# A change to a kernel

A Trainium2 kernel in raw Bass. Each change is traced through the code before it is run; then its result is given, and at the end why.

## The inputs

From the reference program:

~~~python
kernel_name = 'mk_decoder_postln_d1_seqx_r8_4bc967'
~~~

The reference program's inputs, by name, type and shape:

~~~text
x: float32 [32, 64, 512]
ctx_4096: float32 [32, 64, 512]
L0_xattn_Wq: float32 [512, 64]
L0_xattn_Wk: float32 [512, 64]
L0_xattn_Wv: float32 [512, 64]
L0_xattn_Wo: float32 [64, 512]
L0_xattn_bo: float32 [64]
L0_xattn_g: float32 [1, 64, 1]
L0_ffn_w_gate: float32 [1376, 512]
L0_ffn_w_up: float32 [1376, 512]
L0_ffn_w_down: float32 [512, 1376]
~~~

## The kernel

This version passes the check below. Parts that the changes do not touch are left out, as marked.

~~~python
import itertools
import math
from contextlib import ExitStack
import concourse.bass as bass
from concourse import mybir
from concourse.bass import ds
ALU = mybir.AluOpType
ACT = mybir.ActivationFunctionType
F32 = mybir.dt.float32
BF16 = mybir.dt.bfloat16
FP8 = mybir.dt.float8e4
I32 = mybir.dt.int32
X = mybir.AxisListType.X
P = 128
class Chain:
# ... lines 16 to 18 left out
    def link(self, ins, alone=False):
        self.count = self.count + 1
        ins.then_inc(self.sem, 1)
        if alone:
            self.wait_alone(self.eng, self.sem, self.before_loop + self.count)
        else:
            self.eng.wait_ge(self.sem, self.before_loop + self.count)
# ... lines 26 to 34 left out
def decoder_kernel(nc, x, ctx_in, Wq, Wk, Wv, Wo, bo, g, w_gate, w_up, w_down, out):
    B, C, L = x.shape
    HID, DIM = Wq.shape
    DH = DIM
    HEADS = HID // DH
    FFN = w_gate.shape[0]
    GRP = 32
    T = B * C // P
    NJ = HID // P
    NT = L // P
    KT = L // P
# ... lines 46 to 50 left out
    SCALE = float(DH) ** -0.5
    TINY = 2.0 ** math.floor(math.log2(1e-30))
    LG = L // 4
    CL = 8
    CHUNKS = LG // CL
    with ExitStack() as stack:
        def sb(name, shape, dt=F32):
            return stack.enter_context(nc.sbuf_tensor(name, shape, dt))
        def sem(name):
            return stack.enter_context(nc.semaphore(name))
        bank = [stack.enter_context(nc.psum_tensor(f"bank{i}", [P, 512], F32)) for i in range(8)]
        xt = sb("xt", [P, T, L])
        ident = sb("ident", [P, P])
        ident_bf = sb("ident_bf", [P, P], BF16)
        wg_area = sb("wg_area", [P, KT * FFN // 2])
        wgT = wg_area[:].bitcast(BF16).rearrange("p (k f) -> p k f", k=KT)
        wuT = sb("wuT", [P, KT, FFN], BF16)
# ... lines 68 to 74 stand in the diff
        st6 = sb("st6", [P, 6])
        mv = sb("mv", [P, 2])
        carrier = sb("carrier", [1, 16], I32)
        eps_tile = sb("eps_tile", [P, 1])
        vare = sb("vare", [P, 1])
        rstd = sb("rstd", [P, 1])
        AREA = 29264
        big = sb("big", [P, AREA])
        off = 0
        def cut(n):
            nonlocal off
            off += n
            assert off <= AREA
            return big[:, off - n:off]
# ... lines 89 to 104 left out
        wqn = wg_area[:, 0:NJ * 3 * C].rearrange("p (t c) -> p t c", t=NJ)
        wkn = wg_area[:, NJ * 3 * C:NJ * 6 * C].rearrange("p (t c) -> p t c", t=NJ)
        wvn = wg_area[:, NJ * 6 * C:NJ * 7 * C].rearrange("p (t c) -> p t c", t=NJ)
        won = wg_area[0:C, NJ * 7 * C:NJ * 7 * C + HID]
        woT = wg_area[:, NJ * 7 * C + HID:NJ * 8 * C + HID].rearrange("p (t c) -> p t c", t=NJ)
        off = 0
        EK = cut(2 * NJ * L).rearrange("p (b j n) -> p b j n", b=2, j=NJ)
        EQ = cut(2 * NT * HID).rearrange("p (b i h) -> p b i h", b=2, i=NT)
        ET = cut(NT * HID).rearrange("p (i h) -> p i h", i=NT)
        PTs = cut(NJ * L).rearrange("p (j n) -> p j n", j=NJ)
# ... lines 115 to 121 stand in the diff
        qmax = cut(2 * NT * HEADS).rearrange("p (b i h) -> p b i h", b=2, i=NT)
# ... lines 123 to 129 stand in the diff
        off = 0
        hs = cut(FFN)
        hh = cut(FFN)
        hy = cut(FFN)
        h8 = cut(FFN // 4).bitcast(FP8)
        hq = cut(FFN // 2).bitcast(BF16)
        hqT = cut(FT * P // 2).bitcast(BF16).rearrange("p (f t) -> p f t", f=FT)
        xy = cut(L)
        x8 = cut(L // 4).bitcast(FP8)
# ... lines 139 to 172 left out
        s.x1_ready = sem("x1_ready")
        s.x1s_ready = sem("x1s_ready")
        s.ctx_loaded = sem("ctx_loaded")
        s.klog_ready = sem("klog_ready")
        s.qlog_ready = sem("qlog_ready")
        s.k_max_ready = sem("k_max_ready")
        s.k_exp_done = sem("k_exp_done")
        s.q_shifted = sem("q_shifted")
        s.q_exp_done = sem("q_exp_done")
        s.q_rec_ready = sem("q_rec_ready")
        s.p_ready = sem("p_ready")
        s.ctxT_ready = sem("ctxT_ready")
        s.ctxT_copied = sem("ctxT_copied")
        s.kT_ready = sem("kT_ready")
        s.kT_copied = sem("kT_copied")
        s.at_ready = sem("at_ready")
        s.at_copied = sem("at_copied")
        s.gt_ready = sem("gt_ready")
        s.gt_copied = sem("gt_copied")
        s.pqT_ready = sem("pqT_ready")
        s.pqT_copied = sem("pqT_copied")
        s.y_ready = sem("y_ready")
        s.y_biased = sem("y_biased")
        s.y_squared = sem("y_squared")
        s.y_ss = sem("y_ss")
        s.y_normed = sem("y_normed")
        s.yT_ready = sem("yT_ready")
        s.x2_added = sem("x2_added")
        s.x2_ready = sem("x2_ready")
# ... lines 202 to 219 left out
        ctx_tok = ctx_in.rearrange("(t b) c l -> t (b c) l", b=2)
        out_tok = out.rearrange("(t b) c l -> t (b c) l", b=2)
        DN = L // P
        GU = 2 * FT
        ITEMS = DN + GU
        EARLY = 6
        carriers = itertools.cycle(range(16))
        def wait_alone(dve, semaphore, value):
            dve.wait_ge(semaphore, value)
            if not isinstance(value, int):
                k = next(carriers)
                dve.memset(carrier[:, k:k + 1], 0)
        def groups(a):
            return a.rearrange("p (g k) -> p g k", k=GRP)
        def spread(a, n):
            return a.unsqueeze(2).to_broadcast([a.shape[0], n, GRP])
        block = stack.enter_context(nc.Block())
        @block.sync
        def _(sp):
            sp.dma_start(wqn[:, :, C:2 * C], Wq.rearrange("(t p) c -> p t c", p=P)).then_inc(s.small_loaded, 16)
            sp.dma_start(wkn[:, :, C:2 * C], Wk.rearrange("(t p) c -> p t c", p=P)).then_inc(s.small_loaded, 16)
            sp.dma_start(wvn, Wv.rearrange("(t p) c -> p t c", p=P)).then_inc(s.small_loaded, 16)
            sp.dma_start(won, Wo).then_inc(s.small_loaded, 16)
            sp.dma_start(bo_all[:], bo.rearrange("(a c) -> a c", a=1).to_broadcast([P, C])).then_inc(s.small_loaded, 16)
            for h in range(2):
                sp.dma_start(g8[C * h:C * h + C, :], g.rearrange("a c b -> (a c) b")).then_inc(s.small_loaded, 16)
            def load_w(slot, src):
                rows, cols = src.shape
                sp.dma_start(wst[0:rows, slot, 0:cols], src).then_inc(s.w_loaded[slot], 16)
# ... lines 249 to 255 left out
            sp.dma_start(xt[:], x_tok).then_inc(s.xt_loaded, 16)
# ... lines 257 to 259 left out
            with sp.Fori(0, FT - 1) as i:
                for w, src in enumerate((w_gate, w_up)):
                    sp.wait_ge(s.w_quantized, 2 * i + w + DN - 1)
                    load_w(w, src[ds(i * P, P), :])
            for w, src in enumerate((w_gate, w_up)):
                sp.wait_ge(s.w_quantized, ITEMS - 3 + w)
                load_w(w, src[(FT - 1) * P:FFN, :])
            sp.dma_start(ctxs, ctx_tok[0]).then_inc(s.ctx_loaded, 16)
            with sp.Fori(1, T) as t:
                sp.wait_ge(s.klog_ready, 8 * t)
                sp.wait_ge(s.ctxT_ready, t)
                sp.dma_start(ctxs, ctx_tok[t]).then_inc(s.ctx_loaded, 16)
# ... lines 272 to 276 left out
        def _(pool):
            ch = Chain(pool, s.pool_chain, wait_alone)
            ch.link(pool.memset(ident[:], 0.0))
            ch.link(pool.affine_select(out=ident[:], in_=ident[:], compare_op=ALU.not_equal, fill=1.0, base=0,
                                       pattern=[[-1, P]], channel_multiplier=1))
            pool.tensor_copy(ident_bf[:], ident[:]).then_inc(s.consts, 1)
# ... lines 283 to 291 left out
            def shift_w(q, slot, rows, cols):
                pool.wait_ge(s.w_scaled, q + 1)
                src = groups(wst[0:rows, slot, 0:cols])
                pool.tensor_tensor(src, src, spread(q_inv[0:rows, slot, 0:cols // GRP], cols // GRP),
# ... lines 296 to 307 left out
            for c in range(2):
                copy_q(c, c, True)
            with pool.Fori(1, CHUNKS // 2) as i:
                for k in range(2):
                    shift_w(2 * i + k + DN + EARLY - 2, k, P, L)
                    copy_q(2 * i + k, k)
            for w in range(2):
                shift_w(ITEMS - 2 + w, w, FR, L)
            def ln_rsqrt(n):
# ... lines 317 to 326 stand in the diff
                    e = EQ[:, par, i].rearrange("p (h d) -> p h d", d=DH)
                    r = qsum[:, par, HEADS * i:HEADS * (i + 1)].unsqueeze(2).to_broadcast([P, HEADS, DH])
                    pool.tensor_tensor(e, e, r, ALU.mult).then_inc(s.p_ready, 1)
            def norm_y(b, par):
                y = Ysb[:, :, C * par:C * par + C]
                pool.wait_ge(s.y_biased, b + 1)
                pool.tensor_tensor(Ysq, y, y, ALU.mult).then_inc(s.y_squared, 1)
# ... lines 334 to 356 stand in the diff
                pool.wait_ge(s.h_inv_ready, t + 1)
                pool.tensor_tensor(groups(hy), groups(hh), spread(hk[1], GH), ALU.mult).then_inc(s.hy_ready, 1)
            scale_h(0)
            with pool.Fori(1, T) as t:
                ch.enter(t - 1, 1)
                scale_h(t)
                ln_rsqrt(2 * T - 1 + t)
            ch.leave(T - 1)
            ln_rsqrt(3 * T - 1)
        @block.vector
        def _(dve):
            ch = Chain(dve, s.dve_chain, wait_alone)
            def group_scales(src, amax, inv, scale):
                ch.link(dve.tensor_reduce(amax, groups(src), X, ALU.max, apply_absolute_value=True))
                ch.link(dve.tensor_scalar(amax.bitcast(I32), amax.bitcast(I32), 0x7F800000, None, ALU.bitwise_and))
                ch.link(dve.tensor_scalar(scale, amax, TINY, 2.0 ** -7, ALU.max, ALU.mult))
                return dve.tensor_scalar(inv.bitcast(I32), scale.bitcast(I32), -1.0, float(254 << 23),
                                         ALU.mult, ALU.add)
            def to_fp8(o8, y):
                return dve.tensor_scalar(o8, y, 240.0, -240.0, ALU.min, ALU.max, saturate=False)
            def scale_w(q, slot, rows, cols, loaded):
                gr = cols // GRP
                dve.wait_ge(s.w_loaded[slot], loaded)
                group_scales(wst[0:rows, slot, 0:cols],
                             *(a[0:rows, slot, 0:gr] for a in (q_amax, q_inv, q_scale))).then_inc(s.w_scaled, 1)
            def quantize_w(q, slot, rows, cols, first=False):
                gr = cols // GRP
                wait_alone(dve, s.w_shifted, q + 1)
                ch.link(to_fp8(w8[0:rows, slot, 0:cols], wst[0:rows, slot, 0:cols]), alone=True)
                if not first:
                    wait_alone(dve, s.w_transposed, q - 1)
                dve.tensor_tensor(groups(wbf[0:rows, slot, 0:cols]), groups(w8[0:rows, slot, 0:cols]),
                                  spread(q_scale[0:rows, slot, 0:gr], gr), ALU.mult).then_inc(s.w_quantized, 1)
# ... lines 390 to 403 left out
            def shift_scores(c, k):
                dve.wait_ge(s.scores_ready, c + 1)
                scores = bank[k][:, 0:CL * B].rearrange("p (l m) -> p l m", m=B)
                ch.link(dve.tensor_reduce(s_max[:, k], scores, X, ALU.max))
                dve.tensor_tensor(sc[:, k], scores, s_max[:, k].unsqueeze(2).to_broadcast([P, CL, B]),
                                  ALU.subtract).then_inc(s.scores_shifted, 1)
            def probs(c, k, first=False):
                dve.wait_ge(s.exp_ready, c + 1)
                ch.link(dve.tensor_reduce(s_sum[:, k], sc[:, k], X, ALU.add))
                ch.link(dve.reciprocal(s_sum[:, k], s_sum[:, k]))
                ch.link(dve.tensor_tensor(sc[:, k], sc[:, k], s_sum[:, k].unsqueeze(2).to_broadcast([P, CL, B]),
# ... lines 415 to 419 left out
            def add_msg(c, k):
                for a in range(2):
                    dve.wait_ge(s.msg_ready, 2 * c + a + 1)
                    m = bank[4 + 2 * k + a][:].rearrange("p (l h tj) -> p h tj l", l=CL // 2, h=2)
                    for h in range(2):
                        rows = slice(C * h, C * h + C)
                        r = xt[rows].rearrange("p t (j l) -> p (t j) l", j=4)[:, :, ds(c * CL + a * (CL // 2), CL // 2)]
                        last = dve.scalar_tensor_tensor(out=r, in0=r, scalar=2.0, in1=m[rows, h],
                                                        op0=ALU.mult, op1=ALU.add)
# ... lines 429 to 433 left out
            def turn(i):
                for k in range(2):
                    c = 2 * i + k
                    h = c + EARLY - 2
                    shift_scores(c, k)
                    quantize_w(DN + h, k, P, L)
                    add_msg(c - 2, k)
                    probs(c, k)
                    last = isinstance(i, int) and k == 1
                    scale_w(DN + h + 1, 1 - k, FR if last else P, L, 16 * (DN // 2 + EARLY // 2) + 16 * i + 16 * k)
            with dve.Fori(1, CHUNKS // 2 - 1) as i:
                ch.enter(i - 1, 16)
                turn(i)
            ch.leave(CHUNKS // 2 - 2)
            turn(CHUNKS // 2 - 1)
            scale_w(ITEMS - 1, 1, FR, L, gu_loaded(GU - 1))
            add_msg(CHUNKS - 2, 0)
            quantize_w(ITEMS - 2, 0, FR, L)
# ... lines 452 to 526 stand in the diff
                ch.link(dve.tensor_tensor(groups(xy), groups(xt[:, t, :]), spread(xk[1], GX), ALU.mult), alone=True)
                ch.link(to_fp8(x8, xy), alone=True)
                if not isinstance(t, int):
                    wait_alone(dve, s.xqT_ready, t)
                dve.tensor_tensor(groups(xqb), groups(x8), spread(xk[2], GX), ALU.mult).then_inc(s.xq_ready, 1)
            def hidden(t):
                for c, (c0, w) in enumerate(CH):
                    dve.wait_ge(s.silu_ready, NC * t + c + 1)
                    if c == 0 and not isinstance(t, int):
# ... lines 536 to 540 left out
            def quantize_h(t):
                wait_alone(dve, s.hy_ready, t + 1)
                ch.link(to_fp8(h8, hy), alone=True)
                if not isinstance(t, int):
# ... lines 545 to 547 left out
            def result(t):
                dve.wait_ge(s.down_ready, t + 1)
                ch.link(dve.tensor_tensor(yo, xt[:, t, :], bank[7][:], ALU.add), alone=True)
                layernorm(2 * T + t, xo, yo, stored=16 * t).then_inc(s.out_ready, 1)
            quantize_x(0)
            hidden(0)
            with dve.Fori(1, T) as t:
                ch.enter(t - 1, 12)
# ... lines 556 to 559 left out
            ch.leave(T - 1)
# ... lines 561 to 563 left out
        def _(act):
            def copy(dst, src):
                return act.activation(dst, src, ACT.Copy)
            for w, dst in enumerate((WqT, WkT)):
                for par in range(2):
                    act.wait_ge(s.proj_transposed, 2 * w + par + 1)
                    copy(dst[:, par], bank[4 + 2 * w + par][:]).then_inc(s.proj_copied, 1)
            act.wait_ge(s.wo_transposed, 1)
# ... lines 572 to 578 stand in the diff
                src = bank[2 + w][:].bitcast(BF16)[:, 0:KT * P].rearrange("p (k r) -> p k r", k=KT)
                copy((wgT, wuT)[w][:, :, r0], src[:, :, 0:rows]).then_inc(s.w_copied, 1)
            def copy_down(q, w):
                act.wait_ge(s.w_transposed, q + 1)
                lo = bank[2 * w][:].bitcast(BF16).rearrange("p (f o) -> p f o", o=P)
                hi = bank[2 * w + 1][:].bitcast(BF16).rearrange("p (f o) -> p f o", o=P)
                o0 = slice(P * q, P * q + P)
                copy(wdT[:, 0:8, o0], lo)
                copy(wdT[:, 8:FT - 1, o0], hi[:, 0:FT - 9])
                copy(wdT[0:FR, FT - 1, o0], hi[0:FR, FT - 9]).then_inc(s.w_copied, 1)
            for q in range(DN):
                copy_down(q, q % 2)
            for h in range(EARLY):
                copy_gu(DN + h, h % 2, P, slice(h // 2 * P, h // 2 * P + P))
            act.wait_ge(s.consts, 9)
            act.wait_ge(s.x_loaded, 16 * 6)
            def copy_x(c, k):
                for h in range(2):
                    rows = slice(C * h, C * h + C)
                    src = x64[rows].rearrange("c n (j l) -> c n j l", j=2)[:, :, :, ds(c * CL, CL)]
                    last = copy(xs[rows, k, :, 2 * h:2 * h + 2].rearrange("c l j n -> c n j l"), src)
                last.then_inc(s.xs_ready, 1)
            def turn(i, copies=True):
                for k in range(2):
                    c = 2 * i + k
                    act.wait_ge(s.scores_shifted, c + 1)
                    act.activation(sc[:, k], sc[:, k], ACT.Exp, scale=float(C) ** -0.5).then_inc(s.exp_ready, 1)
                    if copies:
                        act.wait_ge(s.scores_ready, c + 1)
                        copy_x(c + 2, k)
                    late = not (isinstance(i, int) and i == 0)
                    if late:
                        copy_gu(c + DN + EARLY - 2, k, P, ds((i + EARLY // 2 - 1) * P, P))
                    act.wait_ge(s.pT_ready, c + 1)
                    if late:
                        act.wait_ge(s.msg_ready, 2 * c - 2)
                    for j in range(4):
                        rows = slice(B * j, B * j + B)
                        last = copy(pd[rows, k, :, :, :, j], pT[rows, k].rearrange("p l (t h) -> p l h t", h=2))
                    last.then_inc(s.pd_ready, 1)
            copy_x(0, 0)
            copy_x(1, 1)
            turn(0)
            with act.Fori(1, CHUNKS // 2 - 1) as i:
                turn(i)
# ... lines 624 to 673 stand in the diff
                for c, (c0, w) in enumerate(CH):
                    act.wait_ge(s.gu_ready, NC * t + c + 1)
                    if not isinstance(t, int):
                        act.wait_ge(s.h_ready, NC * t + c + 1 - NC)
                    act.activation(hs[:, c0:c0 + w], bank[1 + c][:, 0:w], ACT.Silu).then_inc(s.silu_ready, 1)
            def copy_h(t):
                act.wait_ge(s.hT_ready, 2 * t + 1)
                src = bank[0][:].bitcast(BF16).rearrange("p (f n) -> p f n", n=P)
                copy(hqT[:, 0:6], src[:, 0:6]).then_inc(s.hT_copied, 1)
                act.wait_ge(s.hT_ready, 2 * t + 2)
                copy(hqT[:, 6:FT - 1], src[:, 0:FT - 7])
                copy(hqT[0:FR, FT - 1], src[0:FR, FT - 7]).then_inc(s.hT_copied, 1)
# ... lines 686 to 691 left out
        def _(pe):
            pe.wait_ge(s.consts, 9)
            pe.wait_ge(s.small_loaded, 16 * 7)
            for w, src in enumerate((wqn, wkn)):
                for par in range(2):
                    for j in range(NJ):
                        last = pe.transpose(bank[4 + 2 * w + par][:, P * j:P * j + P],
                                            src[:, j, C - C * par:3 * C - C * par], ident[:])
                    last.then_inc(s.proj_transposed, 1)
            pe.wait_ge(s.proj_copied, 4)
            for j in range(NJ):
                last = pe.transpose(bank[4][:, C * j:C * j + C], won[:, P * j:P * j + P], ident[0:C, 0:C])
            last.then_inc(s.wo_transposed, 1)
            pe.wait_ge(s.wo_copied, 1)
# ... lines 706 to 712 stand in the diff
                pe.wait_ge(s.w_copied, q - 1)
                o = bank[2 + w][:].bitcast(BF16)
                for k in range(KT):
                    last = pe.transpose(o[:, P * k:P * k + rows], wbf[0:rows, w, P * k:P * k + P],
                                        ident_bf[0:rows, 0:rows])
                last.then_inc(s.w_transposed, 1)
            def transpose_down(q, w):
                pe.wait_ge(s.w_quantized, q + 1)
# ... lines 721 to 753 left out
            def turn(i, ahead=True):
                early = isinstance(i, int) and i == 0
                for k in range(2):
                    c = 2 * i + k
                    if ahead:
                        scores(c + 2, k)
                    if not early:
                        transpose_gu(c + DN + EARLY - 2, k, P)
                    messages(c, k, early)
            pe.wait_ge(s.b_copied, 2)
            for c in range(2):
                scores(c, c, True)
            turn(0)
            with pe.Fori(1, CHUNKS // 2 - 1) as i:
                turn(i)
            turn(CHUNKS // 2 - 1, False)
            for w in range(2):
# ... lines 771 to 833 stand in the diff
                    for j in range(NJ):
# ... lines 835 to 859 stand in the diff
                    pe.wait_ge(s.x2_ready, T)
                o = bank[0][:].bitcast(BF16)
                for k in range(KT):
                    last = pe.transpose(o[:, P * k:P * k + P], xqb[:, P * k:P * k + P], ident_bf[:])
                last.then_inc(s.xqT_ready, 1)
                pe.wait_ge(s.xqT_copied, t + 1)
                for c, (c0, w) in enumerate(CH):
                    if not isinstance(t, int):
# ... lines 868 to 872 left out
            def down(t, next_t):
# ... lines 874 to 884 left out
                if not (isinstance(t, int) and t == 0):
# ... lines 886 to 911 left out
~~~

## The check

Each version is built for the chip and then run in the instruction-level simulator with its race detector on. The run must end, and the outputs must be finite and agree with the reference within bounds. A version can fail by a data race, a semaphore race, a deadlock, NaN or inf, wrong values, a read of memory that it has not written, or a refusal by the build. The simulator fills memory that was never written with NaN and refuses most reads of bytes that still belong to an earlier tile. The race detector takes semaphore waits and drains, with what follows from them, as order. Queue order serves between TensorE's matmuls and transposes, except in the row-tile case below; on another engine it does not order a compute instruction's write after an earlier compute instruction's read, whatever the distance. It also counts as data races, when nothing orders them, two engines on one PSUM bank and 32-partition quadrant, reads included; two matmuls from different row tiles of one tiling mode into one bank and quadrant; and two Pool instructions in which different Q7 cores both read or both write the same 16 partitions, the cores being counted from each operand's start partition. A wait on an engine's compute instruction covers its earlier compute instructions. Most reads of SBUF or PSUM bytes last written under another tensor's name are refused, padding included.

## Change 1, to the kernel above

~~~diff
--- before.py
+++ after.py
@@ -68,7 +68,7 @@
         wdT = sb("wdT", [P, FT, L], BF16)
         WqT = sb("WqT", [P, 2, HID])
         WkT = sb("WkT", [P, 2, HID])
-        Bs = sb("Bs", [C, NJ, P])
+        Bs = sb("Bs", [P, NJ, P])
         bo_all = sb("bo_all", [P, C])
         g8 = sb("g8", [P, 1])
         minus_half = sb("minus_half", [P, 4])
@@ -115,7 +115,7 @@
         x1s = cut(L)
         ctxs = big[:, ctx_at:ctx_at + L]
         ctxT = cut(NT * P).rearrange("p (i c) -> p i c", i=NT)
-        ATs = cut(HID)[0:C, :]
+        ATs = cut(HID)
         GTs = cut(NJ * C).rearrange("p (j o) -> p j o", j=NJ)
         Ysb = cut(NT * P).rearrange("p (i o) -> p i o", i=NT)
         Ysq = cut(NT * C).rearrange("p (i o) -> p i o", i=NT)
@@ -123,7 +123,7 @@
         qsum = cut(2 * NT * HEADS).rearrange("p (b n) -> p b n", b=2)
         kneg = cut(2 * NJ).rearrange("p (b n) -> p b n", b=2)
         ksum = cut(2 * NJ).rearrange("p (b n) -> p b n", b=2)
-        krec = cut(NJ)
+        krec = cut(2 * NJ).rearrange("p (b n) -> p b n", b=2)
         yss = cut(NT)
         yrn = cut(NT)
         assert off <= ctx_at
@@ -317,10 +317,6 @@
                 pool.wait_ge(s.ln_var, n + 1)
                 ch.link(pool.tensor_tensor(vare[:], mv[:, 1:2], eps_tile[:], ALU.add))
                 pool.tensor_tensor(rstd[:], vare[:], minus_half[:, 0:1], ALU.pow).then_inc(s.ln_rstd, 1)
-            def ln1(t, n):
-                ln_rsqrt(n)
-                pool.wait_ge(s.x1_ready, t + 1)
-                pool.tensor_copy(x1s, xt[:, t, :]).then_inc(s.x1s_ready, 1)
             def norm_p(b, par):
                 pool.wait_ge(s.q_rec_ready, b + 1)
                 for i in range(NT):
@@ -334,23 +330,34 @@
                 pool.wait_ge(s.y_ss, b + 1)
                 ch.link(pool.tensor_tensor(yrn, yss, minus_half[:], ALU.pow))
                 pool.tensor_tensor(y, y, yrn.unsqueeze(2).to_broadcast([P, NT, C]), ALU.mult).then_inc(s.y_normed, 1)
-            ln1(0, 0)
+            def slot(b, par, t, front=True, y=True):
+                if y:
+                    norm_y(b - 1, 1 - par)
+                if par == 0:
+                    if front:
+                        if not (isinstance(t, int) and t == T - 1):
+                            ln_rsqrt(2 * t + 1)
+                    if y:
+                        ln_rsqrt(2 * t)
+                    if not (isinstance(t, int) and t == T - 1):
+                        pool.wait_ge(s.qlog_ready, 8 * t + 8)
+                        pool.wait_ge(s.x1_ready, t + 2)
+                        pool.tensor_copy(x1s, xt[:, t + 1, :]).then_inc(s.x1s_ready, 1)
+                if front:
+                    norm_p(b + 1, 1 - par)
+            ln_rsqrt(0)
+            pool.wait_ge(s.x1_ready, 1)
+            pool.tensor_copy(x1s, xt[:, 0, :]).then_inc(s.x1s_ready, 1)
             norm_p(0, 0)
-            def turn(t):
-                norm_p(2 * t + 1, 1)
-                norm_y(2 * t, 0)
-                pool.wait_ge(s.qlog_ready, 8 * t + 8)
-                ln1(t + 1, 2 * t + 1)
-                norm_p(2 * t + 2, 0)
-                norm_y(2 * t + 1, 1)
-                ln_rsqrt(2 * t + 2)
-            turn(0)
+            slot(0, 0, 0, y=False)
+            slot(1, 1, 0)
             with pool.Fori(1, T - 1) as t:
                 ch.enter(t - 1, 4)
-                turn(t)
+                slot(2 * t, 0, t)
+                slot(2 * t + 1, 1, t)
             ch.leave(T - 2)
-            norm_p(2 * T - 1, 1)
-            norm_y(2 * T - 2, 0)
+            slot(2 * T - 2, 0, T - 1)
+            slot(2 * T - 1, 1, T - 1, front=False)
             norm_y(2 * T - 1, 1)
             ln_rsqrt(2 * T - 1)
             def scale_h(t):
@@ -452,75 +459,111 @@
             quantize_w(ITEMS - 1, 1, FR, L)
             add_msg(CHUNKS - 1, 1)
             dve.wait_ge(s.msg_added, 2 * CHUNKS)
-            def layernorm(n, dst, src, stored=0):
+            def ln_stats(src):
                 ch.link(dve.bn_stats(st6[:], src), alone=True)
                 dve.bn_aggr(mv[:], st6[:]).then_inc(s.ln_var, 1)
+            def ln_apply(n, dst, src, stored=0):
                 if not isinstance(stored, int) or stored:
                     dve.wait_ge(s.out_stored, stored)
                 dve.wait_ge(s.ln_rstd, n + 1)
                 return dve.tensor_scalar(dst, src, mv[:, 0:1], rstd[:], ALU.subtract, ALU.mult)
-            def front(b, par):
-                def q_sum(i):
-                    dve.wait_ge(s.q_exp_done, 4 * b + i + 1)
-                    ch.link(dve.tensor_reduce(qsum[:, par, HEADS * i:HEADS * (i + 1)],
-                                              EQ[:, par, i].rearrange("p (h d) -> p h d", d=DH), X, ALU.add))
-                for i in range(4):
-                    dve.wait_ge(s.klog_ready, 4 * b + i + 1)
-                    dve.tensor_reduce(kneg[:, par, i:i + 1], bank[i % 2][:], X, ALU.max,
-                                      negate=True).then_inc(s.k_max_ready, 1)
-                    dve.wait_ge(s.qlog_ready, 4 * b + i + 1)
-                    q = bank[4 + i % 2][:].rearrange("p (h d) -> p h d", d=DH)
-                    ch.link(dve.tensor_reduce(qmax[:, par, i], q, X, ALU.max))
-                    if i == 0 and not (isinstance(b, int) and b < 2):
-                        dve.wait_ge(s.pqT_ready, 4 * b - 4)
-                    dve.tensor_tensor(EQ[:, par, i].rearrange("p (h d) -> p h d", d=DH), q,
-                                      qmax[:, par, i].unsqueeze(2).to_broadcast([P, HEADS, DH]),
-                                      ALU.subtract).then_inc(s.q_shifted, 1)
-                    if i:
-                        q_sum(i - 1)
-                q_sum(3)
+            def layernorm(n, dst, src, stored=0):
+                ln_stats(src)
+                return ln_apply(n, dst, src, stored)
+            def maxima(b, par, i):
+                dve.wait_ge(s.klog_ready, 4 * b + i + 1)
+                dve.tensor_reduce(kneg[:, par, i:i + 1], bank[i % 2][:], X, ALU.max,
+                                  negate=True).then_inc(s.k_max_ready, 1)
+                dve.wait_ge(s.qlog_ready, 4 * b + i + 1)
+                q = bank[4 + i % 2][:].rearrange("p (h d) -> p h d", d=DH)
+                ch.link(dve.tensor_reduce(qmax[:, par, i], q, X, ALU.max))
+                if i == 0 and not (isinstance(b, int) and b < 2):
+                    dve.wait_ge(s.pqT_ready, 4 * b - 4)
+                dve.tensor_tensor(EQ[:, par, i].rearrange("p (h d) -> p h d", d=DH), q,
+                                  qmax[:, par, i].unsqueeze(2).to_broadcast([P, HEADS, DH]),
+                                  ALU.subtract).then_inc(s.q_shifted, 1)
+            def q_sum(b, par, i):
+                dve.wait_ge(s.q_exp_done, 4 * b + i + 1)
+                ch.link(dve.tensor_reduce(qsum[:, par, HEADS * i:HEADS * (i + 1)],
+                                          EQ[:, par, i].rearrange("p (h d) -> p h d", d=DH), X, ALU.add))
+            def q_recs(b, par):
                 dve.reciprocal(qsum[:, par], qsum[:, par]).then_inc(s.q_rec_ready, 1)
-            def back(b, par, t):
+            def bias_y(b, par):
+                dve.wait_ge(s.y_ready, b + 1)
+                dve.tensor_tensor(Ysb[:, :, C * par:C * par + C],
+                                  bank[6][:, 0:NT * C].rearrange("p (i o) -> p i o", o=C),
+                                  bo_all[:].unsqueeze(1).to_broadcast([P, NT, C]), ALU.add).then_inc(s.y_biased, 1)
+            def sum_y(b):
+                dve.wait_ge(s.y_squared, b + 1)
+                ch.link(dve.tensor_reduce(yss, Ysq, X, ALU.add))
+                dve.tensor_scalar(yss, yss, 1e-24, None, ALU.max).then_inc(s.y_ss, 1)
+            def scale_g(b, par):
                 dve.wait_ge(s.k_exp_done, 4 * b + 4)
-                ch.link(dve.reciprocal(krec, ksum[:, par]))
+                ch.link(dve.reciprocal(krec[:, par], ksum[:, par]))
                 dve.wait_ge(s.gt_ready, b + 1)
                 gt = bank[7][:].rearrange("p (j h o) -> p j h o", j=NJ, h=2)
                 for h in range(2):
                     rows = slice(C * h, C * h + C)
-                    dve.tensor_tensor(GTs[rows], gt[rows, :, h], krec[rows].unsqueeze(2).to_broadcast([C, NJ, C]),
+                    dve.tensor_tensor(GTs[rows], gt[rows, :, h],
+                                      krec[rows, par].unsqueeze(2).to_broadcast([C, NJ, C]),
                                       ALU.mult).then_inc(s.gt_copied, 1)
-                dve.wait_ge(s.y_ready, b + 1)
-                dve.tensor_tensor(Ysb[:, :, C * par:C * par + C],
-                                  bank[6][:, 0:NT * C].rearrange("p (i o) -> p i o", o=C),
-                                  bo_all[:].unsqueeze(1).to_broadcast([P, NT, C]), ALU.add).then_inc(s.y_biased, 1)
-                dve.wait_ge(s.y_squared, b + 1)
-                ch.link(dve.tensor_reduce(yss, Ysq, X, ALU.add))
-                dve.tensor_scalar(yss, yss, 1e-24, None, ALU.max).then_inc(s.y_ss, 1)
-            def x2(t, n):
+            def add_y(t):
                 dve.wait_ge(s.yT_ready, t + 1)
                 dve.scalar_tensor_tensor(out=xt[:, t, :], in0=bank[7][:], scalar=g8[:, 0:1], in1=xt[:, t, :],
                                          op0=ALU.mult, op1=ALU.add).then_inc(s.x2_added, 1)
                 wait_alone(dve, s.x2_added, t + 1)
-                layernorm(n, xt[:, t, :], xt[:, t, :]).then_inc(s.x2_ready, 1)
+                ln_stats(xt[:, t, :])
+            def slot(b, par, t, front=True, y=True):
+                even, after = par == 0, not (isinstance(t, int) and t == T - 1)
+                f, fp = b + 1, 1 - par
+                if y:
+                    bias_y(b - 1, fp)
+                if even and after:
+                    ln_stats(xt[:, t + 1, :])
+                if front:
+                    maxima(f, fp, 0)
+                if y:
+                    sum_y(b - 1)
+                if front:
+                    maxima(f, fp, 1)
+                    q_sum(f, fp, 0)
+                if even and after:
+                    ln_apply(2 * t + 1, xt[:, t + 1, :], xt[:, t + 1, :]).then_inc(s.x1_ready, 1)
+                if front:
+                    maxima(f, fp, 2)
+                    q_sum(f, fp, 1)
+                if even and y:
+                    add_y(t - 1)
+                if front:
+                    maxima(f, fp, 3)
+                    q_sum(f, fp, 2)
+                if even and y:
+                    ln_apply(2 * t, xt[:, t - 1, :], xt[:, t - 1, :]).then_inc(s.x2_ready, 1)
+                scale_g(b, par)
+                if front:
+                    q_sum(f, fp, 3)
+                    q_recs(f, fp)
             dve.wait_ge(s.g8_ready, 1)
             layernorm(0, xt[:, 0, :], xt[:, 0, :]).then_inc(s.x1_ready, 1)
-            front(0, 0)
-            def turn(t):
-                front(2 * t + 1, 1)
-                back(2 * t, 0, t)
-                layernorm(2 * t + 1, xt[:, t + 1, :], xt[:, t + 1, :]).then_inc(s.x1_ready, 1)
-                front(2 * t + 2, 0)
-                back(2 * t + 1, 1, t)
-                x2(t, 2 * t + 2)
-            turn(0)
+            maxima(0, 0, 0)
+            for i in range(1, NT):
+                maxima(0, 0, i)
+                q_sum(0, 0, i - 1)
+            q_sum(0, 0, NT - 1)
+            q_recs(0, 0)
+            slot(0, 0, 0, y=False)
+            slot(1, 1, 0)
             with dve.Fori(1, T - 1) as t:
                 ch.enter(t - 1, 22)
-                turn(t)
+                slot(2 * t, 0, t)
+                slot(2 * t + 1, 1, t)
             ch.leave(T - 2)
-            front(2 * T - 1, 1)
-            back(2 * T - 2, 0, T - 1)
-            back(2 * T - 1, 1, T - 1)
-            x2(T - 1, 2 * T - 1)
+            slot(2 * T - 2, 0, T - 1)
+            slot(2 * T - 1, 1, T - 1, front=False)
+            bias_y(2 * T - 1, 1)
+            sum_y(2 * T - 1)
+            add_y(T - 1)
+            ln_apply(2 * T - 1, xt[:, T - 1, :], xt[:, T - 1, :]).then_inc(s.x2_ready, 1)
             def quantize_x(t):
                 dve.wait_ge(s.x2_ready, t + 1)
                 ch.link(group_scales(xt[:, t, :], *xk))
@@ -572,7 +615,7 @@
             copy(woT, bank[4][:, 0:NJ * C].rearrange("p (t c) -> p t c", t=NJ)).then_inc(s.wo_copied, 1)
             act.wait_ge(s.b_ready, 1)
             for h in range(2):
-                act.activation(Bs[:, :, C * h:C * h + C], bank[5 + h][0:C, 0:NJ * C].rearrange("p (j o) -> p j o", j=NJ),
+                act.activation(Bs[:, :, C * h:C * h + C], bank[5 + h][:, 0:NJ * C].rearrange("p (j o) -> p j o", j=NJ),
                                ACT.Copy, scale=SCALE).then_inc(s.b_copied, 1)
             def copy_gu(q, w, rows, r0):
                 act.wait_ge(s.w_transposed, q + 1)
@@ -624,50 +667,63 @@
             turn(CHUNKS // 2 - 1, False)
             for w in range(2):
                 copy_gu(ITEMS - 2 + w, w, FR, slice((FT - 1) * P, FFN))
-            def front(b, par):
-                late = not (isinstance(b, int) and b < 2)
-                for i in range(4):
-                    act.wait_ge(s.k_max_ready, 4 * b + i + 1)
-                    if i == 0 and late:
-                        act.wait_ge(s.kT_ready, 4 * b - 4)
-                        act.wait_ge(s.gt_copied, 2 * b - 2)
-                    act.activation(EK[:, par, i], bank[i % 2][:], ACT.Exp, bias=kneg[:, par, i:i + 1],
-                                   accum_out=ksum[:, par, i:i + 1]).then_inc(s.k_exp_done, 1)
-                    act.wait_ge(s.q_shifted, 4 * b + i + 1)
-                    act.activation(EQ[:, par, i], EQ[:, par, i], ACT.Exp).then_inc(s.q_exp_done, 1)
-            def back(b, par, t):
+            def exps(b, par, i):
+                act.wait_ge(s.k_max_ready, 4 * b + i + 1)
+                if i == 0 and not (isinstance(b, int) and b < 2):
+                    act.wait_ge(s.kT_ready, 4 * b - 4)
+                    act.wait_ge(s.gt_copied, 2 * b - 2)
+                act.activation(EK[:, par, i], bank[i % 2][:], ACT.Exp, bias=kneg[:, par, i:i + 1],
+                               accum_out=ksum[:, par, i:i + 1]).then_inc(s.k_exp_done, 1)
+                act.wait_ge(s.q_shifted, 4 * b + i + 1)
+                act.activation(EQ[:, par, i], EQ[:, par, i], ACT.Exp).then_inc(s.q_exp_done, 1)
+            def copy_k(b, i):
+                act.wait_ge(s.kT_ready, 4 * b + i + 1)
+                if i == 0 and not (isinstance(b, int) and b == 0):
+                    act.wait_ge(s.at_ready, b)
+                copy(ET[:, i], bank[2 + i % 2][:]).then_inc(s.kT_copied, 1)
+            def copy_p(b, j):
+                act.wait_ge(s.pqT_ready, 4 * b + j + 1)
+                if j == 0 and not (isinstance(b, int) and b == 0):
+                    act.wait_ge(s.y_ready, b)
+                copy(PTs[:, j], bank[2 + j % 2][:]).then_inc(s.pqT_copied, 1)
+            def slot(b, par, t, front=True):
                 late = not (isinstance(b, int) and b == 0)
+                f, fp = b + 1, 1 - par
+                rows = slice(C * par, C * par + C)
+                for i in range(2):
+                    copy_k(b, i)
+                if front:
+                    exps(f, fp, 0)
                 if par == 0:
                     act.wait_ge(s.ctxT_ready, t + 1)
                     if late:
                         act.wait_ge(s.at_ready, 2 * t)
                     copy(ctxT, bank[7][:].rearrange("p (i c) -> p i c", i=NT)).then_inc(s.ctxT_copied, 1)
-                for i in range(4):
-                    act.wait_ge(s.kT_ready, 4 * b + i + 1)
-                    if i == 0 and late:
-                        act.wait_ge(s.at_ready, b)
-                    copy(ET[:, i], bank[2 + i % 2][:]).then_inc(s.kT_copied, 1)
+                if front:
+                    exps(f, fp, 1)
+                for i in range(2, 4):
+                    copy_k(b, i)
+                if front:
+                    exps(f, fp, 2)
                 act.wait_ge(s.at_ready, b + 1)
                 if late:
                     act.wait_ge(s.gt_ready, b)
-                copy(ATs, bank[6][0:C, :]).then_inc(s.at_copied, 1)
-                for j in range(4):
-                    act.wait_ge(s.pqT_ready, 4 * b + j + 1)
-                    if j == 0 and late:
-                        act.wait_ge(s.y_ready, b)
-                    copy(PTs[:, j], bank[2 + j % 2][:]).then_inc(s.pqT_copied, 1)
-            front(0, 0)
-            def turn(t):
-                front(2 * t + 1, 1)
-                back(2 * t, 0, t)
-                front(2 * t + 2, 0)
-                back(2 * t + 1, 1, t)
-            turn(0)
+                copy(ATs[rows], bank[6][rows, :]).then_inc(s.at_copied, 1)
+                for j in range(2):
+                    copy_p(b, j)
+                if front:
+                    exps(f, fp, 3)
+                for j in range(2, 4):
+                    copy_p(b, j)
+            for i in range(NT):
+                exps(0, 0, i)
+            slot(0, 0, 0)
+            slot(1, 1, 0)
             with act.Fori(1, T - 1) as t:
-                turn(t)
-            front(2 * T - 1, 1)
-            back(2 * T - 2, 0, T - 1)
-            back(2 * T - 1, 1, T - 1)
+                slot(2 * t, 0, t)
+                slot(2 * t + 1, 1, t)
+            slot(2 * T - 2, 0, T - 1)
+            slot(2 * T - 1, 1, T - 1, front=False)
             def silu(t):
                 act.wait_ge(s.xqT_ready, t + 1)
                 copy(xqT, bank[0][:].bitcast(BF16)[:, 0:L].rearrange("p (k n) -> p k n", k=KT)).then_inc(s.xqT_copied, 1)
@@ -706,7 +762,9 @@
             for h in range(2):
                 rows = slice(C * h, C * h + C)
                 for j in range(NJ):
-                    last = pe.matmul(bank[5 + h][0:C, C * j:C * j + C], wvn[rows, j], woT[rows, j], start=True, stop=True)
+                    for up in range(2):
+                        last = pe.matmul(bank[5 + h][C * up:C * up + C, C * j:C * j + C], wvn[rows, j], woT[rows, j],
+                                         start=True, stop=True)
             last.then_inc(s.b_ready, 1)
             def transpose_gu(q, w, rows):
                 pe.wait_ge(s.w_quantized, q + 1)
@@ -771,63 +829,42 @@
                 transpose_gu(ITEMS - 2 + w, w, FR)
             pe.wait_ge(s.w_copied, ITEMS)
             pe.wait_ge(s.msg_added, 2 * CHUNKS)
-            def front(b, par, t):
-                late = not (isinstance(b, int) and b == 0)
-                if par == 0:
+            def logits(b, par, t, i):
+                late = i >= 2 or not (isinstance(b, int) and b == 0)
+                if i == 0 and par == 0:
                     pe.wait_ge(s.ctx_loaded, 16 * t + 16)
-                for i in range(4):
-                    if late or i >= 2:
-                        pe.wait_ge(s.k_exp_done, 4 * b + i - 1)
-                    pe.matmul(bank[i % 2][:], WkT[:, par, P * i:P * i + P], ctxs, start=True, stop=True
-                              ).then_inc(s.klog_ready, 1)
-                    if i == 0 and par == 0:
-                        pe.wait_ge(s.x1s_ready, t + 1)
-                    if late or i >= 2:
-                        pe.wait_ge(s.q_shifted, 4 * b + i - 1)
-                    pe.matmul(bank[4 + i % 2][:], x1s[:, P * i:P * i + P], WqT[:, par], start=True, stop=True
-                              ).then_inc(s.qlog_ready, 1)
-            def back(b, par, t):
-                late = not (isinstance(b, int) and b == 0)
-                if par == 0:
-                    if late:
-                        pe.wait_ge(s.x2_added, t)
-                    for i in range(NT):
-                        last = pe.transpose(bank[7][:, P * i:P * i + P], ctxs[:, P * i:P * i + P], ident[:])
-                    last.then_inc(s.ctxT_ready, 1)
-                pe.wait_ge(s.k_exp_done, 4 * b + 4)
+                if late:
+                    pe.wait_ge(s.k_exp_done, 4 * b + i - 1)
+                pe.matmul(bank[i % 2][:], WkT[:, par, P * i:P * i + P], ctxs, start=True, stop=True
+                          ).then_inc(s.klog_ready, 1)
+                if i == 0 and par == 0:
+                    pe.wait_ge(s.x1s_ready, t + 1)
+                if late:
+                    pe.wait_ge(s.q_shifted, 4 * b + i - 1)
+                pe.matmul(bank[4 + i % 2][:], x1s[:, P * i:P * i + P], WqT[:, par], start=True, stop=True
+                          ).then_inc(s.qlog_ready, 1)
+            def transpose_k(b, par, i):
+                if i >= 2:
+                    pe.wait_ge(s.kT_copied, 4 * b + i - 1)
+                elif not (isinstance(b, int) and b == 0):
+                    pe.wait_ge(s.pqT_copied, 4 * b + i - 1)
+                for j in range(NJ):
+                    last = pe.transpose(bank[2 + i % 2][:, P * j:P * j + P], EK[:, par, j, P * i:P * i + P], ident[:])
+                last.then_inc(s.kT_ready, 1)
+            def transpose_p(b, par, j):
+                if j >= 2:
+                    pe.wait_ge(s.pqT_copied, 4 * b + j - 1)
+                else:
+                    pe.wait_ge(s.kT_copied, 4 * b + j + 3)
+                if j == 0:
+                    pe.wait_ge(s.p_ready, 4 * b + 4)
                 for i in range(NT):
-                    if i >= 2:
-                        pe.wait_ge(s.kT_copied, 4 * b + i - 1)
-                    elif late:
-                        pe.wait_ge(s.pqT_copied, 4 * b + i - 1)
-                    for j in range(NJ):
-                        last = pe.transpose(bank[2 + i % 2][:, P * j:P * j + P], EK[:, par, j, P * i:P * i + P], ident[:])
-                    last.then_inc(s.kT_ready, 1)
-                pe.wait_ge(s.ctxT_copied, t + 1)
-                if late:
-                    pe.wait_ge(s.y_biased, b)
-                for i in range(NT):
-                    pe.wait_ge(s.kT_copied, 4 * b + i + 1)
-                    last = pe.matmul(bank[6][0:C, :], ctxT[:, i, C * par:C * par + C], ET[:, i],
-                                     start=(i == 0), stop=(i == NT - 1))
-                last.then_inc(s.at_ready, 1)
-                for j in range(NJ):
-                    if j >= 2:
-                        pe.wait_ge(s.pqT_copied, 4 * b + j - 1)
-                    else:
-                        pe.wait_ge(s.kT_copied, 4 * b + j + 3)
-                    if j == 0:
-                        pe.wait_ge(s.p_ready, 4 * b + 4)
-                    for i in range(NT):
-                        last = pe.transpose(bank[2 + j % 2][:, P * i:P * i + P], EQ[:, par, i, P * j:P * j + P], ident[:])
-                    last.then_inc(s.pqT_ready, 1)
-                pe.wait_ge(s.at_copied, b + 1)
-                if par == 1:
-                    pe.wait_ge(s.gt_copied, 2 * b)
-                for j in range(NJ):
-                    last = pe.matmul(bank[7][:, P * j:P * j + P], ATs[:, P * j:P * j + P], Bs[:, j],
-                                     start=True, stop=True)
-                last.then_inc(s.gt_ready, 1)
+                    last = pe.transpose(bank[2 + j % 2][:, P * i:P * i + P], EQ[:, par, i, P * j:P * j + P], ident[:])
+                last.then_inc(s.pqT_ready, 1)
+            def a_product(b, t, i):
+                pe.wait_ge(s.kT_copied, 4 * b + i + 1)
+                return pe.matmul(bank[6][:], ctxT[:, i], ET[:, i], start=(i == 0), stop=(i == NT - 1))
+            def y_product(b):
                 pe.wait_ge(s.gt_copied, 2 * b + 2)
                 pe.wait_ge(s.pqT_copied, 4 * b + 4)
                 for i in range(NT):
@@ -835,25 +872,70 @@
                         last = pe.matmul(bank[6][:, C * i:C * i + C], PTs[:, j, P * i:P * i + P], GTs[:, j],
                                          start=(j == 0), stop=(j == NJ - 1))
                 last.then_inc(s.y_ready, 1)
-            def turn_y(t):
+            def transpose_y(t):
                 pe.wait_ge(s.y_normed, 2 * t + 2)
                 for i in range(NT):
                     last = pe.transpose(bank[7][:, P * i:P * i + P], Ysb[:, i], ident[:])
                 last.then_inc(s.yT_ready, 1)
-            front(0, 0, 0)
-            def turn(t):
-                front(2 * t + 1, 1, t)
-                back(2 * t, 0, t)
-                front(2 * t + 2, 0, t + 1)
-                back(2 * t + 1, 1, t)
-                turn_y(t)
-            turn(0)
+            def slot(b, par, t, front=True, y=True):
+                f, fp = b + 1, 1 - par
+                ft = t if par == 0 else t + 1
+                rows = slice(C * par, C * par + C)
+                for i in range(2):
+                    transpose_k(b, par, i)
+                if y:
+                    y_product(b - 1)
+                if front:
+                    logits(f, fp, ft, 0)
+                if par == 0:
+                    if y:
+                        pe.wait_ge(s.gt_copied, 2 * b)
+                    for i in range(NT):
+                        last = pe.transpose(bank[7][:, P * i:P * i + P], ctxs[:, P * i:P * i + P], ident[:])
+                    last.then_inc(s.ctxT_ready, 1)
+                if front:
+                    logits(f, fp, ft, 1)
+                if par == 0:
+                    pe.wait_ge(s.ctxT_copied, t + 1)
+                if y:
+                    pe.wait_ge(s.y_biased, b)
+                for i in range(2):
+                    a_product(b, t, i)
+                for i in range(2, 4):
+                    transpose_k(b, par, i)
+                if front:
+                    logits(f, fp, ft, 2)
+                for i in range(2, 4):
+                    last = a_product(b, t, i)
+                last.then_inc(s.at_ready, 1)
+                for j in range(2):
+                    transpose_p(b, par, j)
+                if par == 0 and y:
+                    transpose_y(t - 1)
+                if front:
+                    logits(f, fp, ft, 3)
+                for j in range(2, 4):
+                    transpose_p(b, par, j)
+                pe.wait_ge(s.at_copied, b + 1)
+                if par == 0 and y:
+                    pe.wait_ge(s.x2_added, t)
+                if par == 1:
+                    pe.wait_ge(s.gt_copied, 2 * b)
+                for j in range(NJ):
+                    last = pe.matmul(bank[7][:, P * j:P * j + P], ATs[rows, P * j:P * j + P], Bs[rows, j],
+                                     start=True, stop=True)
+                last.then_inc(s.gt_ready, 1)
+            for i in range(NT):
+                logits(0, 0, 0, i)
+            slot(0, 0, 0, y=False)
+            slot(1, 1, 0)
             with pe.Fori(1, T - 1) as t:
-                turn(t)
-            front(2 * T - 1, 1, T - 1)
-            back(2 * T - 2, 0, T - 1)
-            back(2 * T - 1, 1, T - 1)
-            turn_y(T - 1)
+                slot(2 * t, 0, t)
+                slot(2 * t + 1, 1, t)
+            slot(2 * T - 2, 0, T - 1)
+            slot(2 * T - 1, 1, T - 1, front=False)
+            y_product(2 * T - 1)
+            transpose_y(T - 1)
             def gate_up(t):
                 pe.wait_ge(s.xq_ready, t + 1)
                 if isinstance(t, int):
~~~

### Trace

1. The hunks in order.
 - Bs grows to 128 partitions.
 - ATs becomes all partitions of its cut.
 - krec is doubled by parity.
 - Pool: ln1 goes; `slot` orders norm_y, ln_rsqrt, the x1s copy and norm_p.
 - DVE: front/back/x2 become maxima, q_sum, q_recs, bias_y, sum_y, scale_g, add_y, and layernorm splits into ln_stats/ln_apply.
 - ACT: the Bs copy takes all rows of banks 5 and 6; exps, copy_k and copy_p are interleaved.
 - PE: B products go to both partition halves; logits, transpose_k, a_product, transpose_p, y_product and transpose_y are interleaved over banks 0-7. The block wait `pe.wait_ge(s.k_exp_done, 4 * b + 4)` is removed.

2. Sizes. Banks of 512 floats, DH = C = 64 and P = 128 give NJ = NT = 4 and HEADS = 8. The pd rows `B * j` over four j give B = 32, so T = 16. Bs and ATs keep their per-partition bytes; krec adds 4 floats. The value of ctx_at is in left-out lines, so the bound `off <= ctx_at` cannot be formed here; the growth is 16 bytes.

3. B products. Bank 5 receives only h = 0 (rows 0-63) and bank 6 only h = 1 (rows 64-127). Does `up` put two row tiles in one bank? No: `up` moves the output partitions, so it changes the column tile, and the PSUM page of the Trainium skill objects only to different row tiles sharing a bank. Each product has start=True and nothing accumulates. ACT's Bs copy reads all 128 rows, and both halves are written before b_ready.

4. A products. `ctxT[:, i]` is 128 columns, so bank 6 fills all rows, and ATs[rows] takes the half of this parity. Accumulation runs over i = 0..3, with only other banks written between. In slot b, y_product(b-1) writes bank 6 before it, and `pe.wait_ge(s.y_biased, b)` stands between. The earlier A product of b-1 was copied under `at_copied`, awaited in slot b-1. Bank 6 holds.

5. Bank 7. G(par 1) uses rows 64-127 and G(par 0) rows 0-63. G(1) waits gt_copied 2, both reads of G(0). The ctx transposes of b = 2 wait gt_copied 4; ctxT_copied follows, then the y transposes, then `x2_added, t` before the next G. These are ordered.

6. Chain constants. DVE even slot: 4 maxima + 4 q_sum + sum_y + ln_stats + scale_g + ln_stats in add_y = 12. Odd slot: 4 + 4 + 1 + 1 = 10. The total 22 agrees with `ch.enter(t - 1, 22)`. Pool even slot: norm_y and two ln_rsqrt = 3, odd slot 1, total 4; this agrees as well.

7. The removed wait on k_exp_done. transpose_k(b, par, i) reads `EK[:, par, j, P * i:P * i + P]` for all j = 0..3, so even i = 0 needs all four exponentials of b. What orders that now? For i < 2 there is only `elif not (isinstance(b, int) and b == 0): pe.wait_ge(s.pqT_copied, 4 * b + i - 1)`.
 - Middle trip, b = 4: the wait is pqT_copied >= 15, which is copy_p(3, 2). ACT's slot(3) issues `exps(f, fp, 3)`, with f = 4, before copy_p(3, 2), and a wait covers earlier instructions of that engine. All four EK writes are ordered.
 - Last, b = 31: pqT_copied >= 123 is copy_p(30, 2), after exps(31, 3). Ordered.
 - First, b = 0: both branches are skipped, so transpose_k itself waits for nothing.

8. Does something earlier on PE order b = 0? The prologue is `logits(0, 0, 0, i)` for i = 0..3. The i = 2 call waits k_exp_done >= 1 and q_shifted >= 1; the i = 3 call waits k_exp_done >= 2 and q_shifted >= 2. Then slot(0, 0, 0, y=False) starts directly with transpose_k(0, 0, 0). PE therefore knows EK j = 0 and j = 1. EK j = 2 is written by the exponential that makes k_exp_done 3, and j = 3 by the one that makes it 4.
 The latter needs k_max_ready 4, which needs the klog of i = 3, issued by PE just before. PE meets no wait on DVE or ACT between q_shifted >= 2 and the transposes, so it reads EK[:, 0, 2] and EK[:, 0, 3] while ACT has those writes still ahead. q_shifted 2 does not cover k_exp 3 either: DVE's second shift precedes ACT's third exponential. Nothing orders this read and write in SBUF.
 The columns concerned are floats 1024-2047 of `big`. Whether an earlier phase wrote them rests on left-out lines; the missing order does not.

9. LayerNorm numbers. ln_var rises once per ln_stats. DVE: layernorm(0) makes 1, slot(0) makes 2 for xt[1], and ln_apply(1) waits ln_rstd >= 2, fine. slot(1) adds none. At slot(2, 0, 1), ln_stats(xt[2]) makes 3, then `ln_apply(2 * t + 1, ...)` waits ln_rstd >= 4.
 Pool has supplied ln_rstd 2, and in that slot calls `ln_rsqrt(2 * t + 1)` first, waiting ln_var >= 4. The fourth statistic is in add_y(0), after the blocked ln_apply on DVE. Pool and DVE wait on each other, on every schedule. At t = T-1 = 15 only the number 2t = 30 is used and would match, but t = 1 is never passed.

10. Remaining places. krec by parity and GTs: scale_g(b) follows bias_y(b-1), whose y_ready covers the PE reads of GTs. The x1s copy waits `qlog_ready, 8 * t + 8`, so the old x1s is read out first. Both close.

11. Weighing. Two faults stand: the unordered EK read at b = 0, and the stop at t = 1 over the swapped LayerNorm numbers. The EK read comes first in the run, in the first transposes, and occurs whatever the timing. The detector should report a data race between PE and ACT on EK before the kernel reaches the hang at slot 2.

Verdict before the run: it fails with a data race (chance of passing: 2 in 100).

### Result

The version failed with a data race.

~~~text
RaceCondition: Single-core race (core 0)
WRITE(big) without proper synchronization with prior op READ(big) which is PE instruction #819, but this WRITE is only synchronized with PE instructions through #813.
Prior Instruction I-2471 :  PE Matmult out=[dt.float32@bank2_set+256:[[512, 128], [1, 128]]] in=[dt.float32@ident_set:[[128, 128], [1, 128]], dt.float32@big_set+1024:[[29264, 128], [1, 128]]] start_tensor_calc=True stop_tensor_calc=True is_transpose=True tile_size=(128, 128) tile_position=(0, 0) 
Current Instruction I-1639 : ACT Activation wait:S[k_max_ready]>=3 out=[dt.float32@big_set+1024:[[29264, 128], [1, 512]], dt.float32@big_set+14986:[[29264, 128], [1, 1]]] in=[dt.float32@bank0_set:[[512, 128], [1, 512]], dt.float32@big_set+14978:[[29264, 128], [1, 1]], 1, 0] func=ActivationFunctionType.Exp  update:S[k_exp_done]++1
~~~

## Trying a fix

Step 8 found it: PE Matmult I-2471 transposes EK j = 2 (big+1024) into bank2+256 while ACT I-1639, waiting k_max_ready >= 3, still writes it. PE must await k_exp_done >= 4 at b = 0. Step 9's swapped LayerNorm numbers need mending on DVE and Pool too.

~~~diff
--- before.py
+++ after.py
@@ -337,7 +337,7 @@
                     if front:
                         if not (isinstance(t, int) and t == T - 1):
-                            ln_rsqrt(2 * t + 1)
+                            ln_rsqrt(2 * t if y else 1)
                     if y:
-                        ln_rsqrt(2 * t)
+                        ln_rsqrt(2 * t if isinstance(t, int) and t == T - 1 else 2 * t + 1)
                     if not (isinstance(t, int) and t == T - 1):
                         pool.wait_ge(s.qlog_ready, 8 * t + 8)
@@ -529,5 +529,5 @@
                     q_sum(f, fp, 0)
                 if even and after:
-                    ln_apply(2 * t + 1, xt[:, t + 1, :], xt[:, t + 1, :]).then_inc(s.x1_ready, 1)
+                    ln_apply(2 * t if y else 1, xt[:, t + 1, :], xt[:, t + 1, :]).then_inc(s.x1_ready, 1)
                 if front:
                     maxima(f, fp, 2)
@@ -539,5 +539,5 @@
                     q_sum(f, fp, 2)
                 if even and y:
-                    ln_apply(2 * t, xt[:, t - 1, :], xt[:, t - 1, :]).then_inc(s.x2_ready, 1)
+                    ln_apply(2 * t + 1 if after else 2 * t, xt[:, t - 1, :], xt[:, t - 1, :]).then_inc(s.x2_ready, 1)
                 scale_g(b, par)
                 if front:
@@ -849,4 +849,6 @@
                 elif not (isinstance(b, int) and b == 0):
                     pe.wait_ge(s.pqT_copied, 4 * b + i - 1)
+                elif i == 0:
+                    pe.wait_ge(s.k_exp_done, 4)
                 for j in range(NJ):
                     last = pe.transpose(bank[2 + i % 2][:, P * j:P * j + P], EK[:, par, j, P * i:P * i + P], ident[:])
~~~

The four exponentials of b = 0 need nothing after logits on PE, so the new wait closes the race without a cycle. LayerNorm numbers become 0, 1, then 2t and 2t + 1 up to t = 14, then 30 and 31, matching the ln_var increments on both engines. Chain counts stay 22 and 4, and no space is added. A walk through a middle slot finds no further cycle or unordered reuse; the left-out chain code remains a small risk. Chance of passing: 88 in 100.

The patched version passed the check.

The run confirms that the patched version is free of the race and reaches the end with right values; it was not run on a chip. The new `k_exp_done` wait cures the race, since the first `transpose_k` call reads all four slices. It stands before that call's whole loop, so it also holds back the transposes of j = 0 and j = 1, whose slices the prologue waits already covered. The LayerNorm numbers were mended on both engines in the same run, so neither hunk is proven alone, and no run showed the stop at t = 1.

## Why change 1 failed

The deciding rule, that only semaphore waits and drains order two engines here, is the stated check's. The overview of the Trainium skill agrees that engines run in parallel unless a semaphore orders them. Before the change, `pe.wait_ge(s.k_exp_done, 4 * b + 4)` in `back` stood before the reads of every block, and at b = 0 PE had also run `front(1, 1, 0)` first, whose logits wait k_exp_done up to 6. A chip can be harmed: PE can transpose old bytes of `EK` into bank 2, from which ACT copies them into `ET` (not run).

The trace in hindsight. The forecast was right. Step 8 decided it, after step 7 noticed the dropped wait, and both hold.

Step 9's second fault is real by the code, though no run showed it: at t = 1 DVE waits `ln_rstd` >= 4 and Pool waits `ln_var` >= 4, while `ln_var` is 3. In the patched version both first wait for 3 at t = 1, and the statistic of `add_y(0)` is number 3, for which both wait for 4. At t = 15 the number stays 30.

Step 2's B and T were inferred partly from layout, and its `ctx_at` bound rested on left-out lines; the build got past it.

To carry over. When a block is split into interleaved pieces and a wait at its head is dropped, check the first trip separately: the waits that cover later trips may be skipped there, and prologue waits may reach only part of what the first read touches.
